# A change to a kernel

A Trainium2 kernel in raw Bass. Each change is traced through the code before it is run; then its result is given, and at the end why.

## The inputs

From the reference program:

~~~python
kernel_name = 'mk_metaformer_d2_conv_nchw96_b774d8'
~~~

The reference program's inputs, by name, type and shape:

~~~text
x: float32 [16, 96, 96, 96]
L0_conv_w_mask: float32 [512, 96]
L0_conv_w_i1: float32 [288, 105]
L0_conv_b_i1: float32 [288]
L0_conv_w_i2: float32 [96, 288]
L0_conv_b_i2: float32 [96]
L0_conv_w_l1: float32 [144, 96]
L0_conv_b_l1: float32 [144]
L0_conv_w_l2: float32 [288, 144]
L0_conv_b_l2: float32 [288]
L0_conv_w_conv: float32 [96, 32]
L0_ffn_W1: float32 [384, 96]
L0_ffn_b1: float32 [384]
L0_ffn_W2: float32 [96, 384]
L0_ffn_b2: float32 [96]
L1_ffn_W1: float32 [384, 96]
L1_ffn_b1: float32 [384]
L1_ffn_W2: float32 [96, 384]
L1_ffn_b2: float32 [96]
~~~

## The kernel

This version passes the check below. Parts that the changes do not touch are left out, as marked.

~~~python
from contextlib import ExitStack
import numpy as np
import concourse.bass as bass
from concourse import mybir
from concourse.alu_op_type import AluOpType as ALU
F32, BF16, F16 = mybir.dt.float32, mybir.dt.bfloat16, mybir.dt.float16
F8, U16, U32 = mybir.dt.float8e5, mybir.dt.uint16, mybir.dt.uint32
ACT = mybir.ActivationFunctionType
AX = mybir.AxisListType
P = 128
K = 3
J = K * K
PC = 32
PR = P // PC
SLOTS = 8
C = 96
V = 512
HID = 384
HC = HID // P
D1 = C + J
M1 = 3
LH = 72
G = 3
GW = J // G * P
YA = 5
UNITS = G + HC * G + 2
# ... lines 27 to 38 stand in the diff
    def begin(self, rounds):
        self.base, self.done = rounds * (self.per or 0), 0
    def add(self, *made):
        for ins in made:
            ins.then_inc(self.sem, 1)
        self.done += len(made)
        assert self.per is None or self.done <= self.per
    def wait(self):
        if not isinstance(self.base, int) or self.base + self.done > 0:
            self.eng.wait_ge(self.sem, self.base + self.done)
    def link(self, *made):
        self.add(*made)
        self.wait()
def wait_past(eng, sem, value):
    if not isinstance(value, int) or value > 0:
        eng.wait_ge(sem, value)
def hold(eng, passed):
    eng.sem_inc(passed, 1)
def landed(tile, p):
    return tile * 8 + (16 - 8 * p)
def build(nc, x_tok, x_chan, wm_in, wi1_in, wi2_in, wl1_in, wl2_in, wconv_in, bmlp_in, ffn_in, shift_in,
          ident_in, iota_in, table, out):
    NT = x_tok.shape[0]
    NI = NT // SLOTS
    ctx = ExitStack()
    with ctx:
        def sb(name, shape, dt=F32):
            return ctx.enter_context(nc.sbuf_tensor(name, shape, dt))
        def sem(name):
            return ctx.enter_context(nc.semaphore(name))
        ident = sb("ident", [P, P])
# ... lines 70 to 75 left out
        wcT = sb("wcT", [C, V])
# ... lines 77 to 82 left out
        bmlp = sb("bmlp", [C, M1 + 1 + 2])
# ... lines 84 to 100 left out
        xc = [sb(f"xc_{i}", [C, J, P]) for i in range(2)]
        mx = [sb(f"mx_{i}", [P, J]) for i in range(2)]
# ... lines 103 to 115 left out
        wmean = [sb(f"wmean_{i}", [P, 1]) for i in range(2)]
        wrstd = [sb(f"wrstd_{i}", [P, 1]) for i in range(2)]
        prod_pick = sb("prod_pick", [P, J, C])
        win = [sb(f"win_{i}", [P, C]) for i in range(2)]
        winT = sb("winT", [C, P])
        vtop = sb("vtop", [P, 8])
        vidx = sb("vidx", [P, 8], U32)
        wrow = sb("wrow", [P, 2 * C])
        prod_dot = sb("prod_dot", [P, J, C])
        dots = sb("dots", [P, J])
        mix = sb("mix", [P, 3])
        wnorm = sb("wnorm", [P, C])
        inp = sb("inp", [P, D1])
        inpT = sb("inpT", [D1, P])
        z1 = sb("z1", [C, M1 * P])
        h = sb("h", [C, M1, P])
        vcs = sb("vcs", [C, P])
        h1 = sb("h1", [LH + 1, 2, P])
        x1 = [sb(f"x1_{i}", [P, J, C]) for i in range(2)]
        x2 = sb("x2", [P, RING, J, C])
        x3 = [sb(f"x3_{i}", [P, J, C]) for i in range(2)]
        x4 = [sb(f"x4_{i}", [P, J, C]) for i in range(2)]
        cols = sb("cols", [P, 4, J])
        mean_i, var_i, rstd_i, sq_i = (sb(n, [P, SLOTS, J]) for n in ("mean_i", "var_i", "rstd_i", "sq_i"))
        r2 = sb("r2", [P, J])
        cols_i = [sb(f"cols_i{i}", [P, SLOTS, J]) for i in range(4)]
# ... lines 142 to 144 left out
        class Ffn:
            def __init__(self, name, layer, bank):
# ... lines 147 to 152 left out
                self.x8_ready = sem(f"{name}_x8_ready")
# ... lines 154 to 158 left out
        banks = ctx.enter_context(nc.psum_tensor("banks", [P, 8, 512], F32))
        ps_score = [banks[:, i, :] for i in range(2)]
        ps_a, ps_b = banks[:, 2, :], banks[:, 3, :]
        ffn0, ffn1 = Ffn("ffn0", 0, 4), Ffn("ffn1", 1, 6)
# ... lines 163 to 167 left out
        xt_loaded = [sem(f"xt_loaded_{i}") for i in range(2)]
        xc_loaded = [sem(f"xc_loaded_{i}") for i in range(2)]
        score_ready, score_taken = sem("score_ready"), sem("score_taken")
        stats_ready, args_ready, root_ready = sem("stats_ready"), sem("args_ready"), sem("root_ready")
        mom_chain, root_chain = sem("moments_pool_chain"), sem("root_vector_chain")
        root2_ready, pick_ready = sem("root2_ready"), sem("pick_ready")
        prod_pick_ready, win_ready = sem("prod_pick_ready"), sem("win_ready")
        f1_chain = sem("f1_vector_chain")
# ... lines 176 to 182 stand in the diff
        z3_made, h1_ready, conv_made = sem("z3_made"), sem("h1_ready"), sem("conv_made")
        x1_ready = sem("x1_ready")
        x2_ready = sem("x2_ready")
# ... lines 186 to 192 stand in the diff
        block = ctx.enter_context(nc.Block())
        class Step:
            def __init__(self, n, slot, like=None):
# ... lines 196 to 221 stand in the diff
                    loop(n, alone, SLOTS, n)
            if NI > 3:
                with eng.Fori(2, NI - 1) as n:
                    for slot in range(2):
                        body(Step(n, slot, 2 * SLOTS + slot))
                    loop(n, 2, SLOTS, 2)
            if NI > 2:
                for slot in range(2):
                    body(Step(NI - 1, slot))
                loop(NI - 1, 2, 4, NI - 1)
                for slot in range(4, SLOTS):
                    body(Step(NI - 1, slot))
# ... lines 234 to 240 stand in the diff
                return buf[:, index]
            s = buf[:, bass.ds(index, 1)]
            return s.rearrange("p s j c -> p (s j) c") if len(buf.shape) == 4 else s.rearrange("p s j -> p (s j)")
        @block.sync
        def _(sp):
            loads = [(ident[:], ident_in), (iota[:], iota_in),
                     (wm[:], wm_in.rearrange("(q p) c -> p q c", p=P)),
                     (wi1[:], wi1_in), (wi2[:], wi2_in), (wl1[:], wl1_in), (wl2[:], wl2_in),
                     (wconv[:], wconv_in), (bmlp[:], bmlp_in), (shift[:], shift_in),
                     (w1raw[:], ffn_in["w1"]), (w2raw[:], ffn_in["w2"]), (b1raw[:], ffn_in["b1"]),
                     (b2raw[:], ffn_in["b2"])]
            for dst, src in loads:
                sp.dma_start(dst, src).then_inc(w_loaded, 16)
            def load_pixels(t, p):
                wait_past(sp, score_ready, (t - 1) * J)
                hold(sp, passed["sync"])
                sp.dma_start(xc[p][:], x_chan[t] if isinstance(t, int) else
# ... lines 258 to 281 stand in the diff
        @block.tensor
        def _(pe):
            pe.wait_ge(w_loaded, 16 * 14)
            pe.wait_ge(table_ready, 1)
            for q in range(V // P):
                pe.transpose(banks[0:C, 0, q * P:(q + 1) * P], wtab[:, q, C:2 * C], ident[:, :])
            for q in range(2):
                n = LH + q
# ... lines 290 to 295 left out
            def fill(ffn, tile, first, units):
                for u in range(first, first + units):
                    pe.wait_ge(ffn.taken, tile * UNITS + u + 1)
                    bank = banks[:, ffn.bank + u % 2, :]
                    if u < G:
                        if u == 0:
                            pe.wait_ge(ffn.x8_ready, tile + 1)
# ... lines 303 to 306 left out
                    elif u < G + HC * G:
                        c, g = divmod(u - G, G)
                        if c == 0:
                            pe.wait_ge(ffn.taken, tile * UNITS + 2 + g + 1)
                        last = pe.matmul(bank[:, 0:GW], w1q[:, ffn.layer, c * P:(c + 1) * P],
                                         ffn.xT[:, g * GW:(g + 1) * GW], start=True, stop=True)
                    else:
                        j0, j1 = (0, YA) if u == UNITS - 2 else (YA, J)
                        if j0 == 0:
                            pe.wait_ge(ffn.hid_ready, (tile + 1) * HC)
                        for j in range(j0, j1):
                            for c in range(HC):
                                last = pe.matmul(bank[:, (j - j0) * C:(j - j0 + 1) * C],
# ... lines 320 to 359 stand in the diff
                                         wc[0:LH + q, q, j0 * C:j1 * C], start=(q == 0), stop=(q == 1))
                last.then_inc(conv_made, 1)
            def window_sums(n, taken):
                pe.wait_ge(win9_ready, n + 1)
                wait_past(pe, ffn1.taken, taken)
                box = banks[:, ffn1.bank, 0:SLOTS * J]
                for i in range(len(SHIFTS)):
                    pe.matmul(box, shift[:, i, :], win9[:, i, :], start=(i == 0), stop=False)
                for i, (dv, dh) in enumerate(CROSS):
                    part = SHIFTS.index((dv, dh))
                    to, of = (J, 0) if dv < 0 else (0, J)
                    n_col = (SLOTS - 1) * J
                    last = pe.matmul(box[:, to:to + n_col], shift[:, len(SHIFTS) + i, :],
# ... lines 373 to 412 stand in the diff
            def copy(dst, src):
                return nc.scalar.activation(dst, src, ACT.Copy)
            nc.scalar.sem_inc(ffn0.taken, 2)
            nc.scalar.sem_inc(ffn1.taken, 2)
            act.wait_ge(w_pe, 1)
            copy(wcT[:, :], banks[0:C, 0, :])
            for q in range(2):
                copy(wc[0:LH + q, q, 0:5 * C], banks[0:LH + q, 1 + 2 * q, 0:5 * C])
                last = copy(wc[0:LH + q, q, 5 * C:J * C], banks[0:LH + q, 2 + 2 * q, 0:4 * C])
            last.then_inc(w_act, 1)
            def take(ffn, tile, first, units):
                for u in range(first, first + units):
                    act.wait_ge(ffn.filled, tile * UNITS + u + 1)
                    bank = banks[:, ffn.bank + u % 2, :]
                    if u < G:
                        last = copy(ffn.xT[:, u * GW:(u + 1) * GW], bank[0:C, 0:GW])
                    elif u < G + HC * G:
                        c, g = divmod(u - G, G)
                        last = copy(ffn.hid[:, c, g * GW:(g + 1) * GW], bank[:, 0:GW])
                    else:
                        j0, j1 = (0, YA) if u == UNITS - 2 else (YA, J)
                        if j0 == 0:
                            act.wait_ge(ffn.f_ready, tile + 1)
                        last = copy(ffn.y[:, j0:j1, :].rearrange("p j c -> p (j c)"), bank[:, 0:(j1 - j0) * C])
                    last.then_inc(ffn.taken, 1)
            def norm(ffn, x, scale_c, bias_c):
                hold(act, passed["scalar"])
                for j in range(J):
                    last = nc.scalar.activation(ffn.x8[:, j, :], x[:, j, :], ACT.Identity, bias=bias_c[:, j:j + 1],
# ... lines 442 to 489 stand in the diff
            nc.vector.sem_inc(score_taken, 2)
            nc.vector.sem_inc(ffn0.f_ready, 1)
            nc.vector.sem_inc(ffn1.f_ready, 1)
# ... lines 493 to 545 left out
            def pixel_roots(k):
                dve.wait_ge(args_ready, k.moments + 1)
                if k.back is not None:
                    wait_past(dve, ffn0.x8_ready, k.back)
# ... lines 550 to 558 left out
            def group_stats(which, src):
                hold(dve, passed["vector"])
                for j in range(J):
                    last = nc.vector.bn_stats(st3[:, which, j, :], src[:, j, :])
                return last
# ... lines 564 to 570 stand in the diff
                dve.wait_ge(score_taken, (f1 + 1) * J + 2)
                dve.wait_ge(root_ready, f1 + 1)
                f1c.begin(f1)
                f1c.link(nc.vector.tensor_tensor(sim[p][:, :], mx[p][:, :], roots[p][:, 3, :], ALU.mult))
                hold(dve, passed["vector"])
                f1c.link(nc.vector.max(top[p][:, :], sim[p][:, :]))
                hold(dve, passed["vector"])
                f1c.link(nc.vector.max_index(jidx[:, :], top[p][:, :], sim[p][:, :]))
                f1c.link(nc.vector.tensor_copy(jf[:, :], jidx[:, 0:1]))
                f1c.link(nc.vector.tensor_scalar(pick[p][:, :], iota[:, :], jf[:, 0:1], None, ALU.is_equal))
                nc.vector.scalar_tensor_tensor(out=junk[:, 0, :], in0=pick[p][:, :], scalar=1.0, in1=mom[p][:, 1, :],
                                               op0=ALU.mult, op1=ALU.mult, accum_out=wmean[p][:, 0:1])
                nc.vector.scalar_tensor_tensor(out=junk[:, 1, :], in0=pick[p][:, :], scalar=1.0, in1=roots[p][:, 1, :],
                                               op0=ALU.mult, op1=ALU.mult,
                                               accum_out=wrstd[p][:, 0:1]).then_inc(pick_ready, 1)
            def win_pixel(f1, p):
# ... lines 587 to 613 stand in the diff
            def leaky(f2):
                dve.wait_ge(z1_ready, f2 + 1)
                nc.vector.scalar_tensor_tensor(out=h[:].rearrange("c m p -> c (m p)"), in0=z1[:, :], scalar=0.2,
                                               in1=z1[:, :], op0=ALU.mult, op1=ALU.max).then_inc(h_ready, 1)
            def residual1(f2, q):
                dve.wait_ge(conv_made, f2 + 1)
                wait_past(dve, x2_ready, f2 - 1)
                x_in = at(xt, f2 & XT - 1)
                for bank, j0, j1 in ((ps_a, 0, YA), (ps_b, YA, J)):
                    last = nc.vector.tensor_tensor(x1[q][:, j0:j1, :].rearrange("p j c -> p (j c)"),
                                                   x_in[:, j0:j1, :].rearrange("p j c -> p (j c)"),
                                                   bank[:, 0:(j1 - j0) * C], ALU.add)
                last.then_inc(x1_ready, 1)
            def hidden(ffn, tile):
                def relu(c):
                    dve.wait_ge(ffn.taken, tile * UNITS + 2 + G + (c + 1) * G)
                    nc.vector.tensor_scalar(ffn.hid[:, c, :], ffn.hid[:, c, :], b1q[:, ffn.layer, c:c + 1], 0.0,
                                            ALU.add, ALU.max).then_inc(ffn.rounded, 1)
                def round_up(c):
                    dve.wait_ge(ffn.rounded, tile * HC + c + 1)
                    bits = ffn.hid[:, c, :].bitcast(U16)
                    nc.vector.tensor_scalar(bits, bits, TO_E5M2, TO_E5M2, ALU.add,
                                            ALU.subtract).then_inc(ffn.hid_ready, 1)
                relu(0)
                for c in range(1, HC):
# ... lines 639 to 651 stand in the diff
                yield
                dve.wait_ge(box_ready, n + 1)
                lc.add(nc.vector.tensor_scalar(t, w, float(LRN_POLY[-1]), None, ALU.mult))
# ... lines 655 to 682 left out
                nc.vector.scalar_tensor_tensor(out=bias, in0=flat(mean_i), scalar=-1.0, in1=rstd, op0=ALU.mult,
                                               op1=ALU.mult).then_inc(lrn_ready, 1)
                yield
            def run(between, count=None):
                while count != 0 and next(between, "end") != "end":
# ... lines 688 to 733 stand in the diff
            tt = nc.gpsimd.tensor_tensor
            for stored in x4_stored:
                nc.gpsimd.sem_inc(stored, 16)
# ... lines 737 to 739 left out
            mc = Chain(pool, mom_chain, MOMENTS)
            def moments(k):
                pool.wait_ge(stats_ready, k.moments + 1)
                wait_past(pool, root_ready, k.moments)
# ... lines 744 to 755 left out
            def pick_product(f1, p):
                pool.wait_ge(pick_ready, f1 + 1)
                wait_past(pool, win_ready, f1)
                hold(pool, passed["pool"])
                which = pick[p][:, :].rearrange("p (j o) -> p j o", o=1).broadcast_to([P, J, C])
                tt(prod_pick[:, :, :], at(xt, f1 & XT - 1), which, ALU.mult).then_inc(prod_pick_ready, 1)
            def gather(f2):
                pool.wait_ge(vidx_ready, f2 + 1)
                wait_past(pool, inp_ready, f2)
                hold(pool, passed["pool"])
                nc.gpsimd.indirect_dma_start(
                    out=wrow[:, :], out_offset=None, in_=table[:, :],
                    in_offset=bass.IndirectOffsetOnAxis(ap=vidx[:, 0:1], axis=0)).then_inc(wrow_loaded, 16)
            def dot_product(f2):
                pool.wait_ge(wrow_loaded, (f2 + 1) * 16)
                hold(pool, passed["pool"])
                unit = wrow[:, C:2 * C].rearrange("p (o c) -> p o c", o=1).broadcast_to([P, J, C])
                tt(prod_dot[:, :, :], at(xt, f2 & XT - 1), unit, ALU.mult).then_inc(prod_dot_ready, 1)
            def ffn_output(ffn, tile, x, dst, ready):
                pool.wait_ge(ffn.taken, (tile + 1) * UNITS + 2)
                wait_past(pool, ready, tile)
                b2 = b2q[:, ffn.layer, :].rearrange("p (o c) -> p o c", o=1).broadcast_to([P, J, C])
                tt(ffn.f[:, :, :], ffn.y[:, :, :], b2, ALU.add).then_inc(ffn.f_ready, 1)
# ... lines 779 to 790 stand in the diff
                pool.wait_ge(root_ready, k.moments + 1)
                wait_past(pool, lrn_ready, k.root2_image)
                hold(pool, passed["pool"])
                r2c.begin(k.root2)
                slot = k.root2 & SLOTS - 1
                r = roots[k.p][:, 2, :]
                r2c.add(tt(r2[:, :], r, r, ALU.mult))
                nc.gpsimd.tensor_copy(at(mean_i, slot), mom[k.p][:, 2, :])
                nc.gpsimd.tensor_copy(at(var_i, slot), var3[:, 2, :])
# ... lines 800 to 804 left out
            def window_parts(n):
# ... lines 806 to 820 left out
                lp.link(tt(part(2, 2), line(0), line(1), ALU.add),
                        tt(part(1, 0), line(1), line(2), ALU.add),
                        nc.gpsimd.tensor_copy(part(1, 1), line(2)),
                        nc.gpsimd.tensor_copy(part(2, 1), line(0)))
                tt(part(0, 0), part(2, 2), line(2), ALU.add)
# ... lines 826 to 837 stand in the diff
                    keep_root2(k)
# ... lines 839 to 848 stand in the diff
            nc.gpsimd.memset(win9[:], 0.0).then_inc(zeroed, 1)
            pool.wait_ge(zeroed, 1)
# ... lines 851 to 865 left out
def layouts(a):
# ... lines 867 to 872 left out
    bmlp = np.zeros((C, M1 + 3), np.float32)
# ... lines 874 to 876 left out
    both = lambda f: np.stack([f(a[f"L{i}_ffn_W1"], a[f"L{i}_ffn_b1"], a[f"L{i}_ffn_W2"], a[f"L{i}_ffn_b2"])
                               for i in range(2)], 1)
# ... lines 879 to 897 left out
def kernel(**inputs):
# ... lines 899 to 906 left out
    ffn = {k: ap[k] for k in ("w1", "w2", "b1", "b2")}
# ... lines 908 to 912 left out
~~~

## The check

Each version is built for the chip and then run in the instruction-level simulator with its race detector on. The run must end, and the outputs must be finite and agree with the reference within bounds. A version can fail by a data race, a semaphore race, a deadlock, NaN or inf, wrong values, a read of memory that it has not written, or a refusal by the build. The simulator fills memory that was never written with NaN and refuses most reads of bytes that still belong to an earlier tile.

## Change 1, to the kernel above

~~~diff
--- before.py
+++ after.py
@@ -27,12 +27,15 @@
 TO_E5M2 = float(2 ** 31)
 SHIFTS = [(dv, dh) for dv in (0, -1, 1) for dh in (0, -1, 1)]
 CROSS = [(dv, dh) for dv in (-1, 1) for dh in (0, -1, 1)]
-PARTS = dict(load=4, fs=3, f1=2, f2=1, back=0, tail=-1, root2=-2, rear=-10, rtail=-11)
+PARTS = dict(fs=4, f1=3, f2=2, f3=1, back=0, tail=-1, root2=-2, pre=-10, rear=-11, rtail=-12)
 RING = 16
 XT = 4
 ROOT_SEED = float(0x5F3759DF)
 LRN_POLY = np.polynomial.Chebyshev.interpolate(
     lambda w: (2.0 + w) ** -0.75, 6, domain=[0, 25e-4 * C]).convert(kind=np.polynomial.Polynomial).coef
+WIN_TURN = 4
+def score_bank(j):
+    return (j if j < WIN_TURN else j + 1) % 2
 class Chain:
     def __init__(self, eng, sem, per):
         self.eng, self.sem, self.per = eng, sem, per
@@ -176,7 +179,7 @@
         win_turned, winT_ready, win_scored = sem("win_turned"), sem("winT_ready"), sem("win_scored")
         vidx_ready, wrow_loaded = sem("vidx_ready"), sem("wrow_loaded")
         prod_dot_ready, inp_ready = sem("prod_dot_ready"), sem("inp_ready")
-        f2_chain = sem("f2_vector_chain")
+        f2_chain, f3_chain = sem("f2_vector_chain"), sem("f3_vector_chain")
         inp_turned, inpT_ready = sem("inp_turned"), sem("inpT_ready")
         z1_made, z1_ready, h_ready = sem("z1_made"), sem("z1_ready"), sem("h_ready")
         z2_made, vcs_ready = sem("z2_made"), sem("vcs_ready")
@@ -186,7 +189,7 @@
         root2_chain, lrn_pool, lrn_chain = sem("root2_pool_chain"), sem("lrn_pool_chain"), sem("lrn_vector_chain")
         win9_ready, box_made, box_ready = sem("window_parts_ready"), sem("box_made"), sem("box_ready")
         lrn_ready = sem("lrn_ready")
-        cols_ready, x3_ready, x4_ready = sem("rear_columns_ready"), sem("x3_ready"), sem("x4_ready")
+        cols_ready, x3_ready, x4_ready = sem("pre_columns_ready"), sem("x3_ready"), sem("x4_ready")
         x4_stored = [sem(f"x4_stored_{i}") for i in range(2)]
         passed = {e: sem(f"waits_passed_by_{e}") for e in ("sync", "tensor", "scalar", "vector", "pool")}
         zeroed = sem("zeroed")
@@ -196,26 +199,26 @@
                 k = n * SLOTS + slot
                 known = n * SLOTS + slot if isinstance(k, int) else like
                 tile = lambda part: k + PARTS[part] if 0 <= known + PARTS[part] < NT else None
-                self.load, self.fs, self.f1, self.f2 = tile("load"), tile("fs"), tile("f1"), tile("f2")
+                self.fs, self.f1, self.f2, self.f3 = tile("fs"), tile("f1"), tile("f2"), tile("f3")
                 self.back, self.tail, self.root2 = tile("back"), tile("tail"), tile("root2")
-                self.rear, self.rtail = tile("rear"), tile("rtail")
+                self.pre, self.rear, self.rtail = tile("pre"), tile("rear"), tile("rtail")
                 self.p = known % 2
                 self.q = 1 - self.p
-                self.stats = k + 3 if any(0 <= known + PARTS[x] < NT for x in ("fs", "f2", "tail")) else None
-                self.moments = k + 2 if any(0 <= known + PARTS[x] < NT for x in ("f1", "back", "root2")) else None
+                self.stats = k + 4 if any(0 <= known + PARTS[x] < NT for x in ("fs", "f3", "tail")) else None
+                self.moments = k + 3 if any(0 <= known + PARTS[x] < NT for x in ("f1", "back", "root2")) else None
                 self.lrn = n - 1 if known % SLOTS == 1 and self.root2 is not None else None
                 self.root2_image = n - (0 if known % SLOTS >= 2 else 1)
-                self.rear_image = n - (1 if known % SLOTS >= 2 else 2)
+                self.pre_image = n - (1 if known % SLOTS >= 2 else 2)
         def steps(eng, body):
             def loop(n, first, end, like):
                 with eng.Fori(first // 2, end // 2) as pair:
                     for p in range(2):
                         slot = eng.snap(pair * 2 + p)
                         body(Step(n, slot, like * SLOTS + first + p))
-            for slot in (-3, -2, -1):
+            for slot in (-4, -3, -2, -1):
                 body(Step(0, slot))
             for n in range(2):
-                alone = SLOTS if n == NI - 1 else 2 + 2 * n
+                alone = SLOTS if n == NI - 1 else (2, 6)[n]
                 for slot in range(alone):
                     body(Step(n, slot))
                 if alone < SLOTS:
@@ -234,7 +237,7 @@
             for slot in range(4):
                 body(Step(NI, slot))
             loop(NI, 4, SLOTS, NI)
-            for slot in range(3):
+            for slot in range(4):
                 body(Step(NI + 1, slot))
         def at(buf, index):
             if isinstance(index, int):
@@ -258,24 +261,23 @@
                              x_chan[bass.ds(t, 1)].rearrange("k c j p -> (k c) j p")).then_inc(xc_loaded[p], 16)
             def load_tokens(t, p):
                 wait_past(sp, x1_ready, t - XT + 1)
+                hold(sp, passed["sync"])
                 wait_past(sp, stats_ready, t - 1)
                 hold(sp, passed["sync"])
                 sp.dma_start(at(xt, t & XT - 1), x_tok[t] if isinstance(t, int) else
                              x_tok[bass.ds(t, 1)].rearrange("k p j c -> (k p) j c")).then_inc(xt_loaded[p], 16)
-            load_tokens(0, 0)
             sp.wait_ge(table_ready, 1)
             sp.dma_start(table.rearrange("(q p) c -> p q c", p=P), wtab[:]).then_inc(table_stored, 16)
             def body(k):
-                if k.load is not None:
-                    load_tokens(k.load, k.p)
                 if k.fs is not None:
-                    load_pixels(k.fs, k.q)
+                    load_tokens(k.fs, k.p)
+                    load_pixels(k.fs, k.p)
                 if k.rtail is not None:
                     sp.wait_ge(x4_ready, k.rtail + 1)
                     hold(sp, passed["sync"])
                     sp.dma_start(out[k.rtail] if isinstance(k.rtail, int) else
                                  out[bass.ds(k.rtail, 1)].rearrange("k p j c -> (k p) j c"),
-                                 x4[k.q][:]).then_inc(x4_stored[k.q], 16)
+                                 x4[k.p][:]).then_inc(x4_stored[k.p], 16)
             steps(sp, body)
             for stored in x4_stored:
                 sp.wait_ge(stored, 8 * NT + 16)
@@ -320,40 +322,46 @@
                                                  ffn.hid[:, c, j * P:(j + 1) * P], w2q[:, ffn.layer, c, :],
                                                  start=(c == 0), stop=(c == HC - 1))
                     last.then_inc(ffn.filled, 1)
-            def score(f1, p, j0, j1):
+            def score(f1, f2, p, j0, j1):
                 if j0 == 0:
                     pe.wait_ge(xc_loaded[p], landed(f1, p))
                 for j in range(j0, j1):
-                    pe.wait_ge(score_taken, f1 * J + j + 1)
-                    last = pe.matmul(ps_score[(j + p) % 2], xc[p][:, j, :], wcT[:, :], start=True, stop=True)
+                    pe.wait_ge(score_taken, f1 * J + j + (2 if j == WIN_TURN else 1))
+                    if j == WIN_TURN + 1 and f2 is not None:
+                        pe.wait_ge(vidx_ready, f2 + 1)
+                    last = pe.matmul(ps_score[score_bank(j)], xc[p][:, j, :], wcT[:, :], start=True, stop=True)
                     last.then_inc(score_ready, 1)
-            def win_turn(f2, q):
+            def win_turn(f2, p):
                 pe.wait_ge(win_ready, f2 + 1)
-                wait_past(pe, x1_ready, f2)
-                pe.transpose(ps_a[0:C, 0:P], win[q][:, :], ident[:, :]).then_inc(win_turned, 1)
-            def win_scores(f2):
+                wait_past(pe, winT_ready, f2)
+                pe.transpose(ps_a[0:C, 0:P], win[p][:, :], ident[:, :]).then_inc(win_turned, 1)
+            def win_scores(f1, f2):
                 pe.wait_ge(winT_ready, f2 + 1)
-                pe.matmul(ps_b, winT[:, :], wcT[:, :], start=True, stop=True).then_inc(win_scored, 1)
-            def mlp_in(f2):
-                pe.wait_ge(inp_ready, f2 + 1)
+                pe.wait_ge(score_taken, NT * J + 2 if f1 is None else f1 * J + WIN_TURN + 1)
+                pe.matmul(ps_score[0], winT[:, :], wcT[:, :], start=True, stop=True).then_inc(win_scored, 1)
+            def mlp_turn(f3):
+                pe.wait_ge(inp_ready, f3 + 1)
+                wait_past(pe, x1_ready, f3)
                 pe.transpose(ps_a[0:D1, 0:P], inp[:, :], ident[:, :]).then_inc(inp_turned, 1)
-                pe.wait_ge(inpT_ready, f2 + 1)
+            def mlp_in(f3):
+                pe.wait_ge(inpT_ready, f3 + 1)
                 for c in range(M1):
                     last = pe.matmul(ps_b[0:C, c * P:(c + 1) * P], wi1[:, c * C:(c + 1) * C], inpT[:, :],
                                      start=True, stop=True)
                 last.then_inc(z1_made, 1)
-            def mlp_mid(f2):
-                pe.wait_ge(h_ready, f2 + 1)
+            def mlp_mid(f3):
+                pe.wait_ge(h_ready, f3 + 1)
                 for c in range(M1):
                     last = pe.matmul(ps_a[0:C, 0:P], wi2[:, c, :], h[:, c, :], start=(c == 0), stop=(c == M1 - 1))
                 last.then_inc(z2_made, 1)
-                pe.wait_ge(vcs_ready, f2 + 1)
+            def mlp_last(f3):
+                pe.wait_ge(vcs_ready, f3 + 1)
                 for q in range(2):
                     last = pe.matmul(ps_b[0:LH, q * P:(q + 1) * P], wl1[:, q * LH:(q + 1) * LH], vcs[:, :],
                                      start=True, stop=True)
                 last.then_inc(z3_made, 1)
-            def conv(f2):
-                pe.wait_ge(h1_ready, f2 + 1)
+            def conv(f3):
+                pe.wait_ge(h1_ready, f3 + 1)
                 for bank, j0, j1 in ((ps_a, 0, YA), (ps_b, YA, J)):
                     for q in range(2):
                         last = pe.matmul(bank[:, 0:(j1 - j0) * C], h1[0:LH + q, q, :],
@@ -373,40 +381,53 @@
                                      win9[:, part, of:of + n_col], start=False, stop=(i == len(CROSS) - 1))
                 last.then_inc(box_made, 1)
             def body(k):
+                def scores(j0, j1):
+                    if k.f1 is not None:
+                        score(k.f1, k.f2, k.q, j0, j1)
+                def hidden_units(ffn, tile, first, units):
+                    if tile is not None:
+                        fill(ffn, tile, G + first, units)
+                scores(0, 1)
+                if k.tail is not None:
+                    fill(ffn0, k.tail, G + HC * G, 2)
+                if k.f3 is not None:
+                    mlp_turn(k.f3)
+                scores(1, 2)
+                if k.rtail is not None:
+                    fill(ffn1, k.rtail, G + HC * G, 2)
+                if k.rear is not None:
+                    fill(ffn1, k.rear, 0, G)
+                if k.f3 is not None:
+                    mlp_in(k.f3)
                 if k.f2 is not None:
                     win_turn(k.f2, k.q)
-                if k.rtail is not None:
-                    fill(ffn1, k.rtail, G + HC * G, 2)
-                if k.tail is not None:
-                    fill(ffn0, k.tail, G + HC * G, 2)
+                scores(2, 3)
+                hidden_units(ffn1, k.rear, 0, 3)
+                scores(3, WIN_TURN)
+                hidden_units(ffn1, k.rear, 3, 3)
                 if k.f2 is not None:
-                    win_scores(k.f2)
-                if k.f1 is not None:
-                    score(k.f1, k.p, 0, 3)
-                if k.rear is not None:
-                    fill(ffn1, k.rear, 0, G)
-                if k.f1 is not None:
-                    score(k.f1, k.p, 3, 5)
-                if k.rear is not None:
-                    fill(ffn1, k.rear, G, HC * G)
-                if k.f2 is not None:
-                    mlp_in(k.f2)
+                    win_scores(k.f1, k.f2)
+                if k.f3 is not None:
+                    mlp_mid(k.f3)
+                hidden_units(ffn1, k.rear, 6, 3)
+                if k.lrn is not None:
+                    window_sums(k.lrn, (k.rear + 1) * UNITS if k.rear is not None else 2)
+                scores(WIN_TURN, 5)
+                if k.f3 is not None:
+                    mlp_last(k.f3)
+                scores(5, 6)
+                if k.f3 is not None:
+                    conv(k.f3)
+                scores(6, 7)
                 if k.back is not None:
                     fill(ffn0, k.back, 0, G)
-                if k.f1 is not None:
-                    score(k.f1, k.p, 5, 7)
-                if k.back is not None:
-                    fill(ffn0, k.back, G, HC * G)
-                if k.lrn is not None:
-                    window_sums(k.lrn, (k.rear + 1) * UNITS if k.rear is not None else 2)
-                if k.f2 is not None:
-                    mlp_mid(k.f2)
-                if k.f1 is not None:
-                    score(k.f1, k.p, 7, J)
-                if k.f2 is not None:
-                    conv(k.f2)
+                scores(7, 8)
+                hidden_units(ffn0, k.back, 0, 4)
+                scores(8, J)
+                hidden_units(ffn0, k.back, 4, 5)
                 if k.lrn is not None:
                     pe.wait_ge(box_ready, k.lrn + 1)
+                    hold(pe, passed["tensor"])
             steps(pe, body)
         @block.scalar
         def _(act):
@@ -442,48 +463,52 @@
                                                 scale=scale_c[:, j:j + 1], saturate=False)
                 last.then_inc(ffn.x8_ready, 1)
             def body(k):
+                if k.tail is not None:
+                    take(ffn0, k.tail, G + HC * G, 2)
+                if k.f3 is not None:
+                    act.wait_ge(inp_turned, k.f3 + 1)
+                    copy(inpT[:, :], ps_a[0:D1, 0:P]).then_inc(inpT_ready, 1)
+                if k.rtail is not None:
+                    take(ffn1, k.rtail, G + HC * G, 2)
+                if k.rear is not None:
+                    take(ffn1, k.rear, 0, G)
+                if k.f3 is not None:
+                    act.wait_ge(z1_made, k.f3 + 1)
+                    for c in range(M1):
+                        last = nc.scalar.activation(z1[:, c * P:(c + 1) * P], ps_b[0:C, c * P:(c + 1) * P],
+                                                    ACT.Identity, bias=bmlp[:, c:c + 1])
+                    last.then_inc(z1_ready, 1)
                 if k.f2 is not None:
                     act.wait_ge(win_turned, k.f2 + 1)
                     copy(winT[:, :], ps_a[0:C, 0:P]).then_inc(winT_ready, 1)
-                if k.rtail is not None:
-                    take(ffn1, k.rtail, G + HC * G, 2)
-                if k.tail is not None:
-                    take(ffn0, k.tail, G + HC * G, 2)
                 if k.rear is not None:
-                    act.wait_ge(cols_ready, k.rear + 1)
-                    wait_past(act, x4_ready, k.rear - 1)
-                    for j in range(J):
-                        last = nc.scalar.activation(x3[k.p][:, j, :], at(x2, k.rear & RING - 1)[:, j, :],
-                                                    ACT.Identity, bias=cols[:, 1, j:j + 1], scale=cols[:, 0, j:j + 1])
-                    last.then_inc(x3_ready, 1)
-                    act.wait_ge(x3_ready, k.rear + 1)
-                    norm(ffn1, x3[k.p], cols[:, 2, :], cols[:, 3, :])
-                    take(ffn1, k.rear, 0, G)
+                    take(ffn1, k.rear, G, 6)
+                if k.f3 is not None:
+                    act.wait_ge(z2_made, k.f3 + 1)
+                    nc.scalar.activation(vcs[:, :], ps_a[0:C, 0:P], ACT.Tanh,
+                                         bias=bmlp[:, M1:M1 + 1]).then_inc(vcs_ready, 1)
+                if k.rear is not None:
+                    take(ffn1, k.rear, G + 6, HC * G - 6)
+                if k.f3 is not None:
+                    act.wait_ge(z3_made, k.f3 + 1)
+                    for q in range(2):
+                        last = nc.scalar.activation(h1[0:LH, q, :], ps_b[0:LH, q * P:(q + 1) * P], ACT.Relu,
+                                                    bias=bmlp[0:LH, M1 + 1 + q:M1 + 2 + q])
+                    last.then_inc(h1_ready, 1)
                 if k.back is not None:
                     act.wait_ge(root_ready, k.moments + 1)
                     act.wait_ge(x1_ready, k.back + 1)
                     norm(ffn0, x1[k.p], roots[k.p][:, 0, :], nb1)
-                if k.rear is not None:
-                    take(ffn1, k.rear, G, HC * G)
-                if k.f2 is not None:
-                    act.wait_ge(inp_turned, k.f2 + 1)
-                    copy(inpT[:, :], ps_a[0:D1, 0:P]).then_inc(inpT_ready, 1)
-                    act.wait_ge(z1_made, k.f2 + 1)
-                    for c in range(M1):
-                        last = nc.scalar.activation(z1[:, c * P:(c + 1) * P], ps_b[0:C, c * P:(c + 1) * P],
-                                                    ACT.Identity, bias=bmlp[:, c:c + 1])
-                    last.then_inc(z1_ready, 1)
-                if k.back is not None:
                     take(ffn0, k.back, 0, G + HC * G)
-                if k.f2 is not None:
-                    act.wait_ge(z2_made, k.f2 + 1)
-                    nc.scalar.activation(vcs[:, :], ps_a[0:C, 0:P], ACT.Tanh,
-                                         bias=bmlp[:, M1:M1 + 1]).then_inc(vcs_ready, 1)
-                    act.wait_ge(z3_made, k.f2 + 1)
-                    for q in range(2):
-                        last = nc.scalar.activation(h1[0:LH, q, :], ps_b[0:LH, q * P:(q + 1) * P], ACT.Relu,
-                                                    bias=bmlp[0:LH, M1 + 1 + q:M1 + 2 + q])
-                    last.then_inc(h1_ready, 1)
+                if k.pre is not None:
+                    act.wait_ge(cols_ready, k.pre + 1)
+                    wait_past(act, x4_ready, k.pre - 1)
+                    for j in range(J):
+                        last = nc.scalar.activation(x3[k.p][:, j, :], at(x2, k.pre & RING - 1)[:, j, :],
+                                                    ACT.Identity, bias=cols[:, 1, j:j + 1], scale=cols[:, 0, j:j + 1])
+                    last.then_inc(x3_ready, 1)
+                    act.wait_ge(x3_ready, k.pre + 1)
+                    norm(ffn1, x3[k.p], cols[:, 2, :], cols[:, 3, :])
             steps(act, body)
         @block.vector
         def _(dve):
@@ -564,7 +589,7 @@
             def score_max(f1, p, j0, j1):
                 for j in range(j0, j1):
                     dve.wait_ge(score_ready, f1 * J + j + 1)
-                    nc.vector.tensor_reduce(mx[p][:, j:j + 1], ps_score[(j + p) % 2], AX.X,
+                    nc.vector.tensor_reduce(mx[p][:, j:j + 1], ps_score[score_bank(j)], AX.X,
                                             ALU.max).then_inc(score_taken, 1)
             f1c = Chain(dve, f1_chain, 5)
             def select(f1, p):
@@ -587,27 +612,28 @@
                 dve.wait_ge(prod_pick_ready, f1 + 1)
                 nc.vector.tensor_reduce(win[p][:, :], prod_pick[:, :, :].rearrange("p j c -> p c j"), AX.X,
                                         ALU.add).then_inc(win_ready, 1)
-            f2c = Chain(dve, f2_chain, 5)
+            f2c, f3c = Chain(dve, f2_chain, 1), Chain(dve, f3_chain, 4)
             def win_vector(f2, between):
                 dve.wait_ge(win_scored, f2 + 1)
                 hold(dve, passed["vector"])
                 f2c.begin(f2)
-                f2c.add(nc.vector.max(vtop[:, :], ps_b))
+                f2c.add(nc.vector.max(vtop[:, :], ps_score[0]))
                 next(between, None)
                 f2c.wait()
                 hold(dve, passed["vector"])
-                nc.vector.max_index(vidx[:, :], vtop[:, :], ps_b).then_inc(vidx_ready, 1)
+                nc.vector.max_index(vidx[:, :], vtop[:, :], ps_score[0]).then_inc(vidx_ready, 1)
                 next(between, None)
-            def mlp_input(f2, q):
+            def mlp_input(f3, q):
                 top_q = top[q][:, 0:1]
-                dve.wait_ge(prod_dot_ready, f2 + 1)
-                dve.wait_ge(pick_ready, f2 + 1)
-                dve.wait_ge(win_ready, f2 + 1)
-                f2c.link(nc.vector.tensor_reduce(dots[:, :], prod_dot[:, :, :], AX.X, ALU.add),
+                dve.wait_ge(prod_dot_ready, f3 + 1)
+                dve.wait_ge(pick_ready, f3 + 1)
+                dve.wait_ge(win_ready, f3 + 1)
+                f3c.begin(f3)
+                f3c.link(nc.vector.tensor_reduce(dots[:, :], prod_dot[:, :, :], AX.X, ALU.add),
                          nc.vector.tensor_scalar(mix[:, 0:1], wrstd[q][:, 0:1], top_q, None, ALU.mult),
                          nc.vector.tensor_scalar(mix[:, 1:2], top_q, -1.0, 1.0, ALU.mult, ALU.add))
                 nc.vector.tensor_tensor(inp[:, C:D1], dots[:, :], roots[q][:, 3, :], ALU.mult)
-                f2c.link(nc.vector.tensor_scalar(wnorm[:, :], win[q][:, :], wmean[q][:, 0:1], mix[:, 0:1],
+                f3c.link(nc.vector.tensor_scalar(wnorm[:, :], win[q][:, :], wmean[q][:, 0:1], mix[:, 0:1],
                                                  ALU.subtract, ALU.mult))
                 nc.vector.scalar_tensor_tensor(out=inp[:, 0:C], in0=wrow[:, 0:C], scalar=mix[:, 1:2],
                                                in1=wnorm[:, :], op0=ALU.mult, op1=ALU.add).then_inc(inp_ready, 1)
@@ -639,13 +665,13 @@
                     relu(c)
                     round_up(c - 1)
                 round_up(HC - 1)
-            def lrn_columns(n, rear):
+            def lrn_columns(n, pre):
                 flat = lambda b: b[:, :, :].rearrange("p s j -> p (s j)")
                 alpha, beta, rstd, bias = (flat(b) for b in cols_i)
                 w, t, rg, arg, xh = (lbuf[:, i, :] for i in range(5))
                 dve.wait_ge(box_made, n + 1)
-                if rear is not None:
-                    dve.wait_ge(cols_ready, rear + 1)
+                if pre is not None:
+                    dve.wait_ge(cols_ready, pre + 1)
                 lc.begin(n)
                 nc.vector.tensor_scalar(w, banks[:, ffn1.bank, 0:SLOTS * J], 1e-4, None,
                                         ALU.mult).then_inc(box_ready, 1)
@@ -688,46 +714,47 @@
                     count = None if count is None else count - 1
             def body(k):
                 between = pixel_roots(k) if k.moments is not None else iter(())
+                def scores(j0, j1, links=0):
+                    for j in range(j0, j1):
+                        if k.f1 is not None:
+                            score_max(k.f1, k.p, j, j + 1)
+                        run(between, links)
+                if k.f3 is not None:
+                    mlp_input(k.f3, k.p)
+                if k.f2 is not None:
+                    win_pixel(k.f2, k.q)
+                scores(0, 3, 3)
+                if k.f3 is not None:
+                    leaky(k.f3)
+                scores(3, WIN_TURN, 3)
                 if k.f2 is not None:
                     win_vector(k.f2, between)
-                if k.f1 is not None:
-                    for j in range(5):
-                        score_max(k.f1, k.p, j, j + 1)
-                        run(between, 2)
+                scores(WIN_TURN, 5, 3)
                 run(between)
-                if k.f2 is not None:
-                    mlp_input(k.f2, k.q)
-                if k.rear is not None:
-                    hidden(ffn1, k.rear)
-                if k.f1 is not None:
-                    score_max(k.f1, k.p, 5, 7)
                 if k.tail is not None:
                     dve.wait_ge(x2_ready, k.tail + 1)
                     last = group_stats(2, at(x2, k.tail & RING - 1))
-                if k.f2 is not None:
-                    leaky(k.f2)
-                if k.back is not None:
-                    hidden(ffn0, k.back)
-                between = lrn_columns(k.lrn, k.rear) if k.lrn is not None else iter(())
-                if k.f1 is not None:
-                    for j in range(7, J):
-                        score_max(k.f1, k.p, j, j + 1)
-                        run(between, 5)
+                scores(5, 6)
+                if k.rear is not None:
+                    hidden(ffn1, k.rear)
+                between = lrn_columns(k.lrn, k.pre) if k.lrn is not None else iter(())
+                if k.f3 is not None:
+                    residual1(k.f3, k.q)
+                scores(6, 7, 9)
+                if k.f3 is not None:
+                    dve.wait_ge(x1_ready, k.f3 + 1)
+                    last = group_stats(0, x1[k.q])
+                scores(7, J, 9)
                 run(between)
-                if k.f2 is not None:
-                    residual1(k.f2, k.q)
                 if k.fs is not None:
-                    dve.wait_ge(xt_loaded[k.q], landed(k.fs, k.q))
+                    dve.wait_ge(xt_loaded[k.p], landed(k.fs, k.p))
                     last = group_stats(1, at(xt, k.fs & XT - 1))
-                if k.f1 is not None:
-                    select(k.f1, k.p)
-                if k.f2 is not None:
-                    dve.wait_ge(x1_ready, k.f2 + 1)
-                    last = group_stats(0, x1[k.q])
                 if k.stats is not None:
                     last.then_inc(stats_ready, 1)
                 if k.f1 is not None:
-                    win_pixel(k.f1, k.p)
+                    select(k.f1, k.p)
+                if k.back is not None:
+                    hidden(ffn0, k.back)
             steps(dve, body)
         @block.gpsimd
         def _(pool):
@@ -779,12 +806,12 @@
                 pool.wait_ge(ffn.f_ready, tile + 2)
                 hold(pool, passed["pool"])
                 tt(dst, x, ffn.f[:, :, :], ALU.add).then_inc(ready, 1)
-            def rear_columns(k):
-                pool.wait_ge(lrn_ready, k.rear_image + 1)
-                wait_past(pool, ffn1.x8_ready, k.rear)
+            def pre_columns(k):
+                pool.wait_ge(lrn_ready, k.pre_image + 1)
+                wait_past(pool, ffn1.x8_ready, k.pre)
                 hold(pool, passed["pool"])
                 for i in range(4):
-                    last = nc.gpsimd.tensor_copy(cols[:, i, :], at(cols_i[i], k.rear & SLOTS - 1))
+                    last = nc.gpsimd.tensor_copy(cols[:, i, :], at(cols_i[i], k.pre & SLOTS - 1))
                 last.then_inc(cols_ready, 1)
             r2c = Chain(pool, root2_chain, 2)
             def keep_root2(k):
@@ -826,12 +853,8 @@
                 tt(part(0, 1), part(2, 2), line(2), ALU.add)
                 tt(part(0, 2), part(2, 2), line(2), ALU.add).then_inc(win9_ready, 1)
             def body(k):
-                if k.rear is not None:
-                    rear_columns(k)
                 if k.moments is not None:
                     moments(k)
-                if k.f2 is not None:
-                    gather(k.f2)
                 if k.tail is not None:
                     ffn_output(ffn0, k.tail, x1[k.q][:, :, :], at(x2, k.tail & RING - 1), x2_ready)
                 if k.root2 is not None:
@@ -839,10 +862,14 @@
                 if k.lrn is not None:
                     window_parts(k.lrn)
                 if k.f2 is not None:
+                    gather(k.f2)
+                if k.pre is not None:
+                    pre_columns(k)
+                if k.rtail is not None:
+                    pool.wait_ge(x4_stored[k.p], landed(k.rtail, k.p))
+                    ffn_output(ffn1, k.rtail, x3[k.p][:, :, :], x4[k.p][:, :, :], x4_ready)
+                if k.f2 is not None:
                     dot_product(k.f2)
-                if k.rtail is not None:
-                    pool.wait_ge(x4_stored[k.q], landed(k.rtail, k.q))
-                    ffn_output(ffn1, k.rtail, x3[k.q][:, :, :], x4[k.q][:, :, :], x4_ready)
                 if k.f1 is not None:
                     pick_product(k.f1, k.p)
             nc.gpsimd.memset(row[:], 0.0)
~~~

### Trace

1. The hunks, in order:
   - PARTS gains f3 and pre and drops load; `score_bank` and `f3_chain` are new.
   - Step counts become stats=k+4 and moments=k+3. The prologue starts at -4, `alone` is (2, 6)[n], and the epilogue has slots 0..3.
   - sync: tokens and pixels both load at fs; the store uses x4[k.p].
   - PE: window scores move from ps_b to ps_score[0]; the MLP is split over ps_a/ps_b and interleaved.
   - ACT: reordered, with norm(ffn1) moved to the pre step.
   - DVE: f2/f3 chains split; body reordered.
   - Pool: rear_columns becomes pre_columns; body reordered.

2. Ranges. Step k has fs=k+4, f1=k+3, f2=k+2, f3=k+1, tail=k-1, root2=k-2, pre=k-10, rear=k-11, rtail=k-12. The first step, -4, gives fs=0. Explicit slots for n=1 are k=8..13, covering the first pre (10), rear (11) and rtail (12). The loop from 14 has every part valid. In image NI-1, slots 2 and 3 loop; slot 3 has fs=NT-1, and slot 4 is printed alone. Image NI slots 4..7 have pre up to NT-3. NI+1 slots 0..3 end rtail at NT-1. The ranges are complete.

3. Counts. stats holds for k=-4..NT (fs, then f3, then tail), so counts 0..NT+4 have no gap. moments holds for -3..NT+1. moments(k) waits `k.moments + 1` = k+4, which is the stats of step k-1: xt tile k+3=f1, x1 tile k=back, x2 tile k-2=root2. These match.

4. Does DVE overwrite st3 while Pool reads it? All three `group_stats` calls come after `run(between)`. That run exhausts pixel_roots, which waited `args_ready`. Closed.

5. Score banks. j=0..8 map to banks 0,1,0,1,1,0,1,0,1.
   - Matmul j=4 waits score_taken f1*9+6; less the initial 2, tiles 0..3 are taken, so bank 1 is free.
   - j=5 (bank 0) waits `vidx_ready`, after max_index has read the window scores.
   - win_scores waits f1*9+5, i.e. j=0..2 taken, so bank 0 is free.
   - j=6 needs 0..4 taken. The next tile's j=0 needs j=7 taken and its j=1 needs j=8.
   - With f1 None (k=NT-3) the wait is NT*9+2, which is all taken.

   No bank meets two engines.

6. ps_a and ps_b. mlp_turn waits x1_ready f3, so residual1 of the previous tile has read both. mlp_in waits inpT_ready, so win_turn may then take ps_a. win_scores waits winT_ready before mlp_mid reuses ps_a. mlp_last follows vcs_ready, and z1 precedes that in ACT's FIFO. conv waits h1_ready. At k=-2 f3 is absent and nothing else holds ps_a. Closed.

7. Parities. xc: fs tile k+4 goes to p, and is scored one step later as k.q. select writes top, pick, wmean and wrstd at p; win_pixel one step later uses k.q and mlp_input two steps later k.p. mlp_input runs before pixel_roots(k) and select(k) overwrite that half. x1 for k+1 lands in q; residual1 waits x2_ready k, so tile k-1 has left it. x3[p] at pre waits x4_ready k-11, which is rtail+1. x4[k.p] fits rtail=k-12.

8. roots[k.p][3] is now read by mlp_input at the same step in which Pool runs moments(k). The destination of the moments arguments lies in left-out lines; the printed lines show DVE making roots and mom as a separate buffer. This stays a residual doubt only.

9. Rings. xt slot of tile k+4 is that of tile k, and x1_ready ≥ k+1 holds after residual1 of k. stats_ready ≥ k+3 means tile k+2 of the same semaphore was consumed. That matters because two DMAs on one semaphore can fill each other's count, as the Trainium skill's DMA page states. x2 has 16 slots against a reach of 9.

10. wrow, prod_dot, vidx. gather(f2) waits inp_ready f2, i.e. mlp_input of f3=f2-1 finished. The next win_vector follows mlp_input, which waited prod_dot_ready and so the gather. f2_chain gets 1 per tile and f3_chain 3+1=4, equal to the declared sizes.

11. FFN units. HC=3, so UNITS=14. ffn1 hidden fills are 3+3+3 and ACT takes 6 then 3. z2 is made before unit 6 is filled, and ACT reads z2 before taking unit 6. window_sums waits (rear+1)*14, i.e. all 12 units taken. The next use of bank 6 follows box_ready.

12. Deadlock in a step with k.lrn, say k=9 or 17: PE places window_sums before score 4. It waits win9_ready, which needs Pool's keep_root2, which waits `root_ready, k.moments + 1`. Does DVE reach root_ready before score 4? It runs links 3×4 in scores 0..3 plus two `next` in win_vector, 14 advances. The length of pixel_roots is left out (about nine lines). The old schedule advanced 2+10=12 before its flush, so 14 is plausibly enough, but the printed lines do not prove it.

13. Other waits in that step. win_vector needs win_scores, which precede window_sums. Pool runs window_parts before gather. lrn_columns waits cols_ready pre+1, whose pre_columns follows the gather; that needs only vidx and inp. ACT's take, z1, winT, take, vcs, take, h1 order matches PE's. residual1 comes after conv in PE order, and conv needs only scores up to 5. At slot 2, pre_columns needs the lrn of slot 1. No cycle appears.

14. nb1 is overwritten by pixel_roots(NT) with back None; hidden(ffn0, NT-1) has already waited for taken units that follow that norm. Closed.

15. Weighing: the riskiest new access is window_scores in bank 0, closed by `pe.wait_ge(vidx_ready, f2 + 1)` at j=5 and by the score_taken wait. The open risk is step 12, a hang if pixel_roots has more than 14 parts. No printed line gives a failure, so the forecast is a pass.

Verdict before the run: it passes the check (chance of passing: 72 in 100).

### Result

The version passed the check.

## Why change 1 passed

A near version failed with a data race:

~~~text
PsumBankConflict: PSUM bank conflict (core 0): Activation READ(banks) and the earlier PE WRITE(banks) both use PSUM bank 3, partitions 0-31, and nothing orders them: the earlier instruction is PE instruction #49 and engine Activation is only synchronized with PE instructions through #48.
Prior Instruction I-616 :  PE Matmult wait:S[winT_ready]>=1 out=[dt.float32@banks_set+1920:[[4096, 96], [1, 128]]] in=[dt.float32@ident_set:[[128, 128], [1, 128]], dt.float32@win_0_set:[[96, 128], [1, 96]]] start_tensor_calc=True stop_tensor_calc=True is_transpose=True tile_size=(128, 128) tile_position=(0, 0)  update:S[win_turned]++1
[cut]
~~~

From that version to this one:

~~~diff
--- before.py
+++ after.py
@@ -335,5 +335,5 @@
                 pe.wait_ge(win_ready, f2 + 1)
                 wait_past(pe, winT_ready, f2)
-                pe.transpose(ps_b[0:C, M1 * P:(M1 + 1) * P], win[p][:, :], ident[:, :]).then_inc(win_turned, 1)
+                pe.transpose(ps_a[0:C, 0:P], win[p][:, :], ident[:, :]).then_inc(win_turned, 1)
             def win_scores(f1, f2):
                 pe.wait_ge(winT_ready, f2 + 1)
@@ -428,4 +428,5 @@
                 if k.lrn is not None:
                     pe.wait_ge(box_ready, k.lrn + 1)
+                    hold(pe, passed["tensor"])
             steps(pe, body)
         @block.scalar
@@ -480,5 +481,5 @@
                 if k.f2 is not None:
                     act.wait_ge(win_turned, k.f2 + 1)
-                    copy(winT[:, :], ps_b[0:C, M1 * P:(M1 + 1) * P]).then_inc(winT_ready, 1)
+                    copy(winT[:, :], ps_a[0:C, 0:P]).then_inc(winT_ready, 1)
                 if k.rear is not None:
                     take(ffn1, k.rear, G, 6)
~~~

The most fragile place is the window transpose, now issued right after `mlp_in`. At that point ACT may still be reading z1 from ps_b, bank 3. The passing code writes `ps_a[0:C, 0:P]`, bank 2, whose last reader is the inpT copy. `pe.wait_ge(inpT_ready, f3 + 1)` in `mlp_in` has already covered that copy. `win_scores` then waits `winT_ready` before `mlp_mid` overwrites ps_a.

The near version wrote `ps_b[0:C, M1 * P:(M1 + 1) * P]`, columns 384 to 511, while z1 occupies columns 0 to 383 of the same bank. Its message names PE instruction #49, a transpose of win_0 waiting `winT_ready` >= 1, hence f2 = 1 beside f3 = 0. ACT is synchronised through #48, likely the last z1 matmul, and its read is likely z1.

The rule comes from the message and the Trainium skill's PSUM page: two engines on one bank and quadrant need ordering even at disjoint columns. That page reports a hardware error and wrong data for such overlaps. The near version on a chip: not run.

The trace in hindsight. Step 6 decided it: "mlp_in waits inpT_ready, so win_turn may then take ps_a". It did not say that ACT's z1 read of bank 3 is still open then, which is what makes the choice of ps_a matter. Step 15 ranked bank 0 as riskiest; those waits recount correctly (9·f1+5 and 9·f1+6).

Steps 4, 8, 12 and 14 leaned on left-out lines, and step 12 guessed that 14 advances (12 from scores 0 to 3, plus 2) are enough. The pass settles in the simulator the hang doubt of step 12 and the roots doubt of step 8.

To carry over. When a PSUM write moves next to another engine's read in a reordered schedule, check every open reader of the whole bank and quadrant, disjoint columns included, and find the wait that orders the last one.
